# A change to a kernel

A Trainium2 kernel in Tile for eight cores. Each change is traced through the code before it is run; then its result is given, and at the end why.

## The inputs

From the reference program:

~~~python
kernel_name = 'mk_seq_postln_d1_jaxref_r8_20e676'
_drawn_inputs = setup_float32
def setup_float32(seed: int=0):
    np.random.seed(seed)
    _w = jnp.asarray
    def _L0_attn_setup():
        import jax, jax.numpy as jnp
        import numpy as np
        N_HEAD = 32
        ROPE_BASE = 10000.0
        def _rope_cos_sin(T, n_elem, dtype):
            theta = 1.0 / ROPE_BASE ** (jnp.arange(0, n_elem, 2, dtype=dtype) / n_elem)
            seq_idx = jnp.arange(T, dtype=dtype)
            idx_theta = jnp.outer(seq_idx, theta)
            idx_theta2 = jnp.concatenate([idx_theta, idx_theta], axis=-1)
            return (jnp.cos(idx_theta2), jnp.sin(idx_theta2))
        def _apply_rope(x, cos, sin):
            d2 = x.shape[-1] // 2
            rot = jnp.concatenate([-x[..., d2:], x[..., :d2]], axis=-1)
            return x * cos + rot * sin
        key = jax.random.key(0)
        k1, k2, k3, k4 = jax.random.split(key, 4)
        B, T, C = (1, 256, 512)
        s_in = 1.0 / np.sqrt(C)
        return {'x': jax.random.normal(k1, (B, T, C), jnp.float32), 'w_attn': jax.random.normal(k2, (3 * C, C), jnp.float32) * s_in, 'w_proj': jax.random.normal(k3, (C, C), jnp.float32) * s_in, 'adapter_wte': jax.random.normal(k4, (10, C), jnp.float32), 'gating': jnp.ones((1,), jnp.float32)}
    _L0_attn_in = _L0_attn_setup()
    def _L0_ffn_setup():
        import jax, jax.numpy as jnp
        import numpy as np
        TOP_K = 2
        SCALING = 32.0 / 64.0
        key = jax.random.key(0)
        ks = jax.random.split(key, 6)
        Bsz, S, Din, Dout, R, E = (4, 256, 512, 512, 64, 16)
        x = jax.random.normal(ks[0], (Bsz, S, Din), dtype=jnp.float32)
        base_w = jax.random.normal(ks[1], (Dout, Din), dtype=jnp.float32) * 0.02
        base_b = jax.random.normal(ks[2], (Dout,), dtype=jnp.float32) * 0.02
        A = jax.random.normal(ks[3], (R, Din), dtype=jnp.float32) * (1.0 / np.sqrt(Din))
        B = jax.random.normal(ks[4], (E, Dout, R), dtype=jnp.float32) * 0.02
        router_w = jax.random.normal(ks[5], (E, Din), dtype=jnp.float32) * 0.02
        return {'x': x, 'base_w': base_w, 'base_b': base_b, 'A': A, 'B': B, 'router_w': router_w}
    _L0_ffn_in = _L0_ffn_setup()
    _d = {'L0_attn_x': _L0_attn_in['x'], 'L0_attn_w_attn': _L0_attn_in['w_attn'], 'L0_attn_w_proj': _L0_attn_in['w_proj'], 'L0_attn_adapter_wte': _L0_attn_in['adapter_wte'], 'L0_attn_gating': _L0_attn_in['gating'], 'L0_ffn_base_w': _L0_ffn_in['base_w'], 'L0_ffn_base_b': _L0_ffn_in['base_b'], 'L0_ffn_A': _L0_ffn_in['A'], 'L0_ffn_B': _L0_ffn_in['B'], 'L0_ffn_router_w': _L0_ffn_in['router_w']}
    _x0 = _d['L0_attn_x']
    _d['L0_attn_x'] = jax.random.normal(jax.random.fold_in(jax.random.key(0), 1), (2, 1024, 512), dtype=_x0.dtype)
    del _x0
    return _d
def setup_float32(seed=0):
    import zlib
    import numpy as np
    out = dict(_drawn_inputs(seed))
    spreads = {}
    factors = {'L0_ffn_base_b': 3.179}
    for name, (base, spread) in spreads.items():
        noise = np.random.default_rng([zlib.crc32(name.encode()), seed]).standard_normal(out[name].shape)
        drawn = base * np.exp(spread * noise) if base else spread * noise
        out[name] = jnp.asarray(drawn.astype(out[name].dtype))
    for name, factor in factors.items():
        out[name] = (out[name] * factor).astype(out[name].dtype)
    return out
def setup_inputs():
    return {k: jnp.asarray(v).astype(jnp.bfloat16) for k, v in setup_float32(0).items()}
~~~

## The kernel

This version passes the check below.

~~~python
import numpy as np
import ml_dtypes
import concourse.bass as bass
from concourse import mybir
from concourse.libnrt import (
    PhysicalAddress,
    get_dma_mask_from_physical,
    logical_to_physical_core_id,
)
BF = mybir.dt.bfloat16
F32 = mybir.dt.float32
I32 = mybir.dt.int32
U32 = mybir.dt.uint32
AF = mybir.ActivationFunctionType
ALU = mybir.AluOpType
AX = mybir.AxisListType
ET = mybir.EngineType
GROUPS = [list(range(8))]
BLOCKS = [(0, 512), (512, 512)]
CHUNKS = [(0, 512, 0), (512, 512, 1)]
LIMIT = 280.0 * 280.0
NEG = -1.0e30
WARM = 8
KEEP = 2
def input_shard_spec():
    return {"L0_attn_x": ("core_a", None, None)}
def _np_bf(a):
    return np.ascontiguousarray(a).astype(ml_dtypes.bfloat16)
def _constants():
    eye = np.eye(128, dtype=np.float32)
    rot = np.zeros((128, 256), np.float32)
    for h in range(8):
        for d in range(16):
            rot[16 * h + d, 32 * h + d] = 1.0
            if d < 8:
                rot[16 * h + d + 8, 32 * h + 16 + d] = -1.0
            else:
                rot[16 * h + d - 8, 32 * h + 16 + d] = 1.0
    dupsum = np.zeros((128, 128), np.float32)
    sumonly = np.zeros((128, 128), np.float32)
    duptop = np.zeros((128, 128), np.float32)
    for j in range(4):
        for d in range(16):
            for s in (0, 16):
                for t in (0, 16):
                    dupsum[32 * j + d + s, 32 * j + d + t] = 1.0
                sumonly[32 * j + d + s, 32 * j + d] = 1.0
                duptop[32 * j + d, 32 * j + d + s] = 1.0
    ones32 = np.zeros((128, 32), np.float32)
    for j in range(4):
        ones32[32 * j : 32 * j + 32, 8 * j : 8 * j + 8] = 1.0
    kk, qq = np.meshgrid(np.arange(128), np.arange(128), indexing="ij")
    mneg = np.where(kk > qq, NEG, 0.0)
    early = np.concatenate([eye, rot, dupsum, ones32, 0.5 * ones32], axis=1)
    selv = np.zeros((2, 128, 128), np.float32)
    for g in range(2):
        for j in range(4):
            for d in range(16):
                selv[g, 32 * j + d, 16 * (4 * g + j) + d] = 1.0
    lsel = np.zeros((2, 128, 8), np.float32)
    for g in range(2):
        for j in range(4):
            lsel[g, 32 * j + 16, 4 * g + j] = 1.0
    amask = np.zeros((128, 4), np.float32)
    for j in range(4):
        amask[32 * j : 32 * j + 32, j] = 1.0
    vmask = np.zeros((128, 128), np.float32)
    for h in range(8):
        vmask[10 * h : 10 * h + 10, 16 * h : 16 * h + 16] = 1.0
    late = np.concatenate(
        [selv[0], selv[1], lsel[0], lsel[1], amask, vmask, duptop, sumonly, mneg], axis=1
    )
    theta = 1.0 / 10000.0 ** (np.arange(0, 16, 2) / 16.0)
    ang = np.outer(np.arange(1024), theta)
    ang = np.concatenate([ang, ang], axis=1)
    tab = np.concatenate([np.cos(ang).T, np.sin(ang).T], axis=0)
    tab = np.concatenate([tab] * 4, axis=0)
    f = np.zeros((128, 21), np.float32)
    f[:, 0] = 1e-5
    f[:, 1] = ((np.arange(128) % 32) < 16).astype(np.float32)
    f[:, 2] = ((np.arange(128) % 32) == 16).astype(np.float32)
    f[:, 3] = ((np.arange(128) % 32) == 17).astype(np.float32)
    f[:, 4:20] = np.arange(16)[None, :]
    f[:, 20] = f[:, 3] * NEG
    return _np_bf(early), _np_bf(late), _np_bf(tab), f
def kernel(tc, ins, outs):
    nc = tc.nc
    with tc.sbuf_pool(name="sb", bufs=1) as pool, tc.sbuf_pool(name="rot", bufs=2) as rot, tc.psum_pool(
        name="ps", bufs=1
    ) as pp:
        with tc.manual_schedule(engines={ET.PE, ET.Activation, ET.DVE, ET.Pool, ET.SP}):
            _body(tc, nc, ins, outs, pool, rot, pp)
class Lane:
    def __init__(self, *gens):
        self.q = list(gens)
        self.kind = None
    def add(self, *gens):
        self.q.extend(gens)
    def _next(self):
        while self.q:
            try:
                self.kind = next(self.q[0])
                return
            except StopIteration:
                self.q.pop(0)
                self.kind = None
    def early(self):
        if self.kind == "A":
            self._next()
    def step(self):
        if self.kind != "A":
            self._next()
    def drain(self):
        while self.q:
            self._next()
def _body(tc, nc, ins, outs, pool, rot, pp):
    PE, ACT, DVE, PO, SP = nc.tensor, nc.scalar, nc.vector, nc.gpsimd, nc.sync
    c_early, c_late, c_tab, c_f = _constants()
    NE, NL = c_early.shape[1], c_late.shape[1]
    d_early = nc.inline_tensor(c_early, name="c_early")
    d_late = nc.inline_tensor(c_late, name="c_late")
    d_tab = nc.inline_tensor(c_tab, name="c_tab")
    d_f = nc.inline_tensor(c_f, name="c_f")
    d_mbig = nc.inline_tensor(
        _np_bf(np.where(np.arange(896)[None, :] - 384 > np.arange(128)[:, None], NEG, 0.0)), name="c_mbig"
    )
    x = ins["L0_attn_x"]
    w = ins["L0_attn_w_attn"]
    NC = len(CHUNKS)
    cst = pool.tile([128, NE], BF, name="cst")
    cl = pool.tile([128, NL], BF, name="cl")
    tab = pool.tile([128, 1024], BF, name="tab")
    mbig = pool.tile([128, 896], BF, name="mbig")
    cf = pool.tile([128, 21], F32, name="cf")
    xt = pool.tile([128, 8, 512], BF, name="xt")
    wn = pool.tile([128, 3, 512], BF, name="wn")
    wte = pool.tile([10, 512], BF, name="wte")
    gat = pool.tile([128, 1], BF, name="gat")
    xres = pool.tile([128, NC, 512], BF, name="xres")
    w2n = pool.tile([128, 4, 128], BF, name="w2n")
    bn = pool.tile([128, 4, 2, 64], BF, name="bn")
    arn = pool.tile([128, 512], BF, name="arn")
    rtn = pool.tile([16, 512], BF, name="rtn")
    biasb = pool.tile([128, 512], BF, name="biasb")
    SP.dma_start(out=cst[:], in_=d_early[:, :])
    for i in range(2):
        (ACT if i == 0 else SP).dma_start(out=xt[:, 2 * i : 2 * i + 2, :],
                                          in_=x[0, 256 * i : 256 * i + 256, :].rearrange("(t p) c -> p t c", p=128))
    pid_s = nc.partition_id(engines=[ET.SP, ET.Activation, ET.DVE])
    hg = pid_s % 4
    ACT.dma_start(
        out=wn[:],
        in_=w.rearrange("(s o) c -> o s c", s=3)[bass.ds(hg * 128, 128), :, :],
    )
    ACT.dma_start(out=tab[:], in_=d_tab[:, :])
    ACT.dma_start(out=cf[:], in_=d_f[:, :])
    SP.dma_start(out=wte[:], in_=ins["L0_attn_adapter_wte"][:, :])
    SP.dma_start(out=cl[:], in_=d_late[:, :])
    SP.dma_start(out=xt[:, 4:8, :], in_=x[0, 512:1024, :].rearrange("(t p) c -> p t c", p=128))
    SP.dma_start(out=gat[:], in_=ins["L0_attn_gating"][:].partition_broadcast(128))
    col = bass.ds(hg * 128, 128)
    with tc.If(pid_s < 4) as cmp:
        SP.dma_start(out=w2n[:], in_=ins["L0_attn_w_proj"].rearrange("(t p) c -> p t c", p=128)[:, :, col])
    with cmp.Else():
        SP.dma_start(out=w2n[:], in_=ins["L0_ffn_base_w"].rearrange("(t p) c -> p t c", p=128)[:, :, col])
    for e in range(2):
        SP.dma_start(
            out=bn[:, :, e, :],
            in_=ins["L0_ffn_B"][bass.ds(pid_s * 2 + e, 1), :, :].rearrange("e (t p) r -> p (e t) r", p=128),
        )
    SP.dma_start(out=arn[0:64, :], in_=ins["L0_ffn_A"][:, :])
    SP.dma_start(out=arn[64:128, :], in_=ins["L0_ffn_A"][:, :])
    SP.dma_start(out=rtn[:], in_=ins["L0_ffn_router_w"][:, :])
    for ci, (c0, cn, _) in enumerate(CHUNKS):
        T = cn // 4
        SP.dma_start(out=xres[:T, ci, :], in_=x[0, bass.ds(hg * T + c0, T), :])
    ident = cst[:, 0:128]
    o = 128
    rotm = cst[:, o : o + 256]; o += 256
    dupsum = cst[:, o : o + 128]; o += 128
    ones_q = cst[:, o : o + 32]; o += 32
    ones_k = cst[:, o : o + 32]; o += 32
    selv = [cl[:, 0:128], cl[:, 128:256]]
    lsel = [cl[:, 256:264], cl[:, 264:272]]
    o = 272
    amask = cl[:, o : o + 4]; o += 4
    vmask = cl[:, o : o + 128]; o += 128
    duptop = cl[:, o : o + 128]; o += 128
    sumonly = cl[:, o : o + 128]; o += 128
    mneg = cl[:, o : o + 128]; o += 128
    eps = cf[:, 0:1]
    mcol = cf[:, 1:2]
    ocol = cf[:, 2:3]
    hcol = cf[:, 3:4]
    hbig = cf[:, 20:21]
    iota16 = cf[:, 4:20]
    warm = pool.tile([128, 1], F32, name="warm")
    wz = pool.tile([128, 512], BF, name="wz")
    DVE.memset(warm[:], 1.0)
    DVE.memset(wz[:], 0.0)
    ACT.preload_act_table_set("natural_log_exp_and_others")
    xT = pool.tile([128, 4, 1024], BF, name="xT")
    wqT = pool.tile([128, 4, 256], BF, name="wqT")
    wkT = pool.tile([128, 4, 256], BF, name="wkT")
    wvT = pool.tile([128, 4, 128], BF, name="wvT")
    qa = [pool.tile([128, 1024], BF, name=f"qa{g}") for g in range(2)]
    ka = [pool.tile([128, 1024], BF, name=f"ka{g}") for g in range(2)]
    kd = [pool.tile([128, 1024], BF, name=f"kd{g}") for g in range(2)]
    odiag = [pool.tile([128, 1024], BF, name=f"odiag{g}") for g in range(2)]
    for g in range(2):
        PO.memset(odiag[g][:], 0.0)
    vaug = pool.tile([128, 8, 8, 32], BF, name="vaug")
    PO.memset(vaug[:, :, :, 16:32], 1.0)
    nmax = pool.tile([128, 1], F32, name="nmax")
    PO.memset(nmax[:], 0.0)
    acol = [pool.tile([128, 1], F32, name=f"acol{b}") for b in range(2)]
    for b in range(2):
        PO.memset(acol[b][:], 1.0)
    SP.dma_start(out=mbig[:], in_=d_mbig[:, :])
    SP.dma_start(out=biasb[:], in_=ins["L0_ffn_base_b"][:].partition_broadcast(128))
    wteT = pool.tile([128, 4, 8, 10], BF, name="wteT")
    akb = [[pool.tile([128, 4, 10], BF, name=f"akb{b}{g}") for g in range(2)] for b in range(2)]
    avb = pool.tile([80, 128], BF, name="avb")
    oa = pool.tile([128, 1024], BF, name="oa")
    wsh = pool.tile([128, 1024], BF, name="wsh")
    wall = pool.tile([128, 8, 1024], BF, name="wall")
    AT = pool.tile([128, 4, 128], BF, name="AT")
    RT = pool.tile([128, 4, 16], BF, name="RT")
    gbuf = [pool.tile([128, 8, 512], BF, name=f"gbuf{c}") for c in range(NC)]
    ysend = [pool.tile([128, 8, cn // 4], BF, name=f"ysend{c}") for c, (_, cn, _) in enumerate(CHUNKS)]
    yrecv = [pool.tile([128, 8, cn // 4], BF, name=f"yrecv{c}") for c, (_, cn, _) in enumerate(CHUNKS)]
    for gb in gbuf:
        PO.memset(gb[:], 0.0)
    wpT = lambda i: wall[:, i, 0:512]
    bwT = lambda i: wall[:, 4 + i, 0:512]
    BT = lambda p: wall[:, p, 512:1024]
    slots = {"a": 0, "b": 1, "f": 2, "n": 0}
    def at(bank, cols, dtype, name):
        n = cols if dtype == F32 else 2 * cols
        return pp.tile([128, n], dtype, name=f"{name}{bank}{'' if dtype == F32 else 'h'}", offset=bank * 2048)
    def mt(dtype=F32):
        return at(7, 512, dtype, "m")
    def ot(dtype=F32):
        return at(6, 512, dtype, "o")
    def st(dtype=F32):
        slots["n"] = (slots["n"] + 1) % 3
        return at(2 * slots["n"], 1024, dtype, "s")
    def f0(dtype=F32):
        return at(2 * slots["f"], 512, dtype, "f")
    def f1(dtype=F32):
        return at(2 * slots["f"] + 1, 512, dtype, "f")
    def warmup(n, al=None):
        t = (al or mt)()
        for _ in range(n):
            PE.matmul(t[:, 0:512], lhsT=wz[:, 0:128], rhs=wz[:], start=True, stop=True)
    def prep_w():
        for s, dst in ((1, wkT), (0, wqT)):
            t = st()
            for kt in range(4):
                PE.matmul(t[:, kt * 256 : kt * 256 + 256], lhsT=wn[:, s, kt * 128 : kt * 128 + 128],
                          rhs=rotm, start=True, stop=True)
            DVE.tensor_copy(dst[:, 0:2, :].rearrange("p a b -> p (a b)"), t[:, 0:512])
            ACT.copy(dst[:, 2:4, :].rearrange("p a b -> p (a b)"), t[:, 512:1024])
    def prep_wv(al):
        t = al(BF)
        for kt in range(4):
            PE.transpose(t[:, kt * 128 : kt * 128 + 128], wn[:, 2, kt * 128 : kt * 128 + 128], ident)
        DVE.tensor_copy(wvT[:].rearrange("p a b -> p (a b)"), t[:, 0:512])
    def xtrans(bi, al, act):
        c0, cn = BLOCKS[bi]
        t0 = c0 // 128
        for half in range(2):
            t = al(BF)
            tt = t[:, 0:1024].rearrange("p (k i c) -> p k i c", k=4, i=2)
            for i in range(2):
                for kt in range(4):
                    PE.transpose(tt[:, kt, i, :], xt[:, t0 + 2 * half + i, kt * 128 : kt * 128 + 128], ident)
            dst = xT[:, :, c0 + 256 * half : c0 + 256 * half + 256]
            src = tt.rearrange("p k i c -> p k (i c)")
            if act == 2:
                ACT.copy(dst, src)
            elif act:
                ACT.copy(dst[:, 2:4], src[:, 2:4])
                DVE.tensor_copy(dst[:, 0:2], src[:, 0:2])
            else:
                DVE.tensor_copy(dst, src)
            yield
    flags = {}
    def proj_qk(bi, al, al2, first):
        c0, cn = BLOCKS[bi]
        sq = [rot.tile([128, 512], BF, name=f"sq{i}") for i in range(4)]
        kc = [rot.tile([128, 512], BF, name=f"kc{g}") for g in range(2)]
        def raw(wT, dst, off, g, s):
            t = al()
            for kt in range(4):
                PE.matmul(t[:, 0:cn], lhsT=wT[:, kt, g * 128 : g * 128 + 128],
                          rhs=xT[:, kt, c0 : c0 + cn], start=kt == 0, stop=kt == 3)
            if first:
                ACT.activation(s[:, 0:cn], t[:, 0:cn], AF.Square)
            DVE.tensor_tensor(out=dst[:, off : off + cn], in0=t[:, 0:cn], in1=tab[:, c0 : c0 + cn], op=ALU.mult)
            if not first:
                DVE.tensor_tensor(out=s[:, 0:cn], in0=dst[:, off : off + cn], in1=dst[:, off : off + cn], op=ALU.mult)
        def fold(g):
            t = al2()
            PE.matmul(t[:, 0:cn], lhsT=dupsum, rhs=kc[g][:, 0:cn], start=True, stop=True)
            if first:
                ACT.copy(ka[g][:, c0 : c0 + cn], t[:, 0:cn])
                DVE.tensor_copy(kd[g][:, c0 : c0 + cn], t[:, 0:cn])
            else:
                DVE.tensor_copy(ka[g][:, c0 : c0 + cn], t[:, 0:cn])
                PO.tensor_copy(kd[g][:, c0 : c0 + cn], ka[g][:, c0 : c0 + cn])
        raw(wkT, kc[0], 0, 0, sq[2])
        yield
        raw(wkT, kc[1], 0, 1, sq[3])
        fold(0)
        yield
        raw(wqT, qa[0], c0, 0, sq[0])
        fold(1)
        yield
        raw(wqT, qa[1], c0, 1, sq[1])
        yield
        o = ones_k if first else ones_q
        return sq, o, o
    def vproj(bi, al, act=False):
        c0, cn = BLOCKS[bi]
        t0, nt = c0 // 128, cn // 128
        t = al()
        for i in range(nt):
            for kt in range(4):
                PE.matmul(t[:, i * 128 : i * 128 + 128], lhsT=xT[:, kt, c0 + i * 128 : c0 + i * 128 + 128],
                          rhs=wvT[:, kt, :], start=kt == 0, stop=kt == 3)
        (ACT.copy if act else DVE.tensor_copy)(vaug[:, t0 : t0 + nt, :, 0:16], t[:, 0:cn].rearrange("p (t h d) -> p t h d", t=nt, h=8))
        yield
    def bound(bi, al, sqs):
        sq, oq, ok = sqs
        c0, cn = BLOCKS[bi]
        DVE.memset(nmax[0:64, :], 0.0)
        t = al()
        for i in range(4):
            PE.matmul(t[32 * i : 32 * i + 32, 0:cn], lhsT=oq if i < 2 else ok, rhs=sq[i][:, 0:cn], start=True, stop=True)
        mx = rot.tile([128, 1], F32, name="mx")
        DVE.tensor_reduce(out=mx[:], in_=t[:, 0:cn], axis=AX.X, op=ALU.max)
        nb = rot.tile([128, 1], BF, name="nb")
        DVE.tensor_tensor(out=nb[:], in0=nmax[:], in1=mx[:], op=ALU.max)
        DVE.tensor_copy(nmax[:], nb[:])
        yield
        t = al(BF)
        PE.transpose(t[0:1, 0:128], nb[:], ident)
        m2 = rot.tile([1, 2], F32, name="m2")
        DVE.tensor_reduce(out=m2[:], in_=t[0:1, 0:128].rearrange("p (a b) -> p a b", a=2), axis=AX.X, op=ALU.max)
        flag = rot.tile([1, 1], I32, name="flag")
        DVE.tensor_scalar(out=flag[:], in0=m2[:, 0:1], scalar1=m2[:, 1:2], scalar2=LIMIT, op0=ALU.mult, op1=ALU.is_gt)
        if bi:
            DVE.tensor_tensor(out=flag[:], in0=flag[:], in1=flags[bi - 1][:], op=ALU.max)
        flags[bi] = flag
        yield
    def adapter_prep(mt):
        t = mt(BF)
        for kt in range(4):
            PE.transpose(t[:, kt * 10 : kt * 10 + 10], wte[:, kt * 128 : kt * 128 + 128], ident[0:10, 0:10])
        DVE.tensor_copy(wteT[:], t[:, 0:40].rearrange("p (k a) -> p k a", k=4).unsqueeze(2).to_broadcast([128, 4, 8, 10]))
        gatf = pool.tile([128, 1], F32, name="gatf")
        DVE.tensor_copy(gatf[:], gat[:])
        yield
        t = mt()
        for g in range(2):
            for kt in range(4):
                PE.matmul(t[:, g * 10 : g * 10 + 10], lhsT=wkT[:, kt, g * 128 : g * 128 + 128],
                          rhs=wteT[:, kt, 0, :], start=kt == 0, stop=kt == 3)
        for kt in range(4):
            PE.matmul(t[0:80, 128:256], lhsT=wteT[:, kt, :, :].rearrange("p a b -> p (a b)"), rhs=wvT[:, kt, :],
                      start=kt == 0, stop=kt == 3)
        akt = pool.tile([128, 20], BF, name="akt")
        DVE.tensor_copy(akt[:], t[:, 0:20])
        DVE.scalar_tensor_tensor(out=avb[:], in0=t[0:80, 128:256], scalar=gatf[0:80, :], in1=vmask[0:80, :],
                                 op0=ALU.mult, op1=ALU.mult)
        yield
        t = mt()
        PE.matmul(t[:, 0:20], lhsT=duptop, rhs=akt[:], start=True, stop=True)
        for b, g in ((0, 0), (0, 1), (1, 0), (1, 1)):
            DVE.scalar_tensor_tensor(out=akb[b][g][:], in0=t[:, g * 10 : g * 10 + 10].unsqueeze(1).to_broadcast([128, 4, 10]),
                                     scalar=acol[b][:], in1=amask.unsqueeze(2).to_broadcast([128, 4, 10]),
                                     op0=ALU.mult, op1=ALU.mult)
        yield
    def adapter_block(bi, mt, evac=False):
        c0, cn = BLOCKS[bi]
        t0, nt = c0 // 128, cn // 128
        t = mt()
        pa = rot.tile([128, 4, 8, 10], F32, name="pa")
        mx = rot.tile([128, 4, 8], F32, name="amx")
        for i in range(nt):
            for g in range(2):
                PE.matmul(t[:, i * 80 + g * 40 : i * 80 + g * 40 + 40],
                          lhsT=qa[g][:, c0 + i * 128 : c0 + i * 128 + 128],
                          rhs=akb[bi][g][:].rearrange("p a b -> p (a b)"), start=True, stop=True)
        v = t[:, 0 : nt * 80].rearrange("p (t h k) -> p t h k", t=nt, h=8)
        if evac:
            DVE.tensor_copy(pa[:, 0:nt], v)
            v = pa[:, 0:nt]
            yield
        DVE.tensor_reduce(out=mx[:, 0:nt], in_=v, axis=AX.X, op=ALU.max)
        DVE.tensor_tensor(out=pa[:, 0:nt], in0=v, in1=mx[:, 0:nt].unsqueeze(3).to_broadcast([128, nt, 8, 10]), op=ALU.subtract)
        yield "A"
        pe_ = rot.tile([128, 4, 8, 10], BF, name="pe_")
        ACT.activation(pe_[:, 0:nt].rearrange("p t h k -> p (t h k)"), pa[:, 0:nt].rearrange("p t h k -> p (t h k)"),
                       AF.Exp, scale=1.0 / float(np.sqrt(512.0)))
        yield
        sm = rot.tile([128, 4, 8], F32, name="asm")
        DVE.tensor_reduce(out=sm[:, 0:nt], in_=pe_[:, 0:nt], axis=AX.X, op=ALU.add)
        DVE.reciprocal(sm[:, 0:nt], sm[:, 0:nt])
        pn = rot.tile([128, 4, 8, 10], BF, name="pn")
        DVE.tensor_tensor(out=pn[:, 0:nt], in0=pe_[:, 0:nt], in1=sm[:, 0:nt].unsqueeze(3).to_broadcast([128, nt, 8, 10]), op=ALU.mult)
        yield
        t = mt(BF)
        for i in range(nt):
            PE.transpose(t[0:80, i * 128 : i * 128 + 128], pn[:, i].rearrange("p h k -> p (h k)"), ident)
        paT = rot.tile([80, 512], BF, name="paT")
        DVE.tensor_copy(paT[:, 0:cn], t[0:80, 0:cn])
        yield
        t = mt()
        PE.matmul(t[:, 0:cn], lhsT=avb[:], rhs=paT[:, 0:cn], start=True, stop=True)
        DVE.tensor_copy(oa[:, c0 : c0 + cn], t[:, 0:cn])
        oadone.add(bi)
        yield
    def wprep(mt):
        t = mt(BF)
        for ot in range(4):
            PE.transpose(t[:, ot * 128 : ot * 128 + 128], w2n[:, ot, :], ident)
            PE.transpose(t[:, 512 + ot * 128 : 512 + ot * 128 + 128], bn[:, ot].rearrange("p e r -> p (e r)"), ident)
        DVE.tensor_copy(wsh[:], t[:])
        with tc.collective(replica_groups=GROUPS, shared_outs=[wall[:]], sems=1, alternate_barrier_sems=True) as cc:
            (r,) = cc.sems
            inc = cc.remote_dma_broadcast_einops(wall[:], wsh[:], remote_sem=r, repeat="R p f -> S p R f")
            cc.wait_inc(r, inc, acquire=[wall[:]])
        yield
        t = mt(BF)
        for it in range(4):
            PE.transpose(t[:, it * 128 : it * 128 + 128], arn[:, it * 128 : it * 128 + 128], ident)
        for it in range(4):
            PE.transpose(t[:, 512 + it * 16 : 512 + it * 16 + 16], rtn[:, it * 128 : it * 128 + 128], ident[0:16, 0:16])
        DVE.tensor_copy(AT[:].rearrange("p a b -> p (a b)"), t[:, 0:512])
        DVE.tensor_copy(RT[:].rearrange("p a b -> p (a b)"), t[:, 512:576])
        yield
    def guard(bi):
        c0, cn = BLOCKS[bi]
        t0, nt = c0 // 128, cn // 128
        rv = nc.values_load(flags[bi][0:1, 0:1], skip_runtime_bounds_check_because="the flag is 0 or 1")
        with tc.If(rv > 0):
            DVE.tensor_copy(acol[bi][:], mcol)
            for g in range(2):
                t = st()
                PE.matmul(t[:, 0:cn], lhsT=sumonly, rhs=qa[g][:, c0 : c0 + cn], start=True, stop=True)
                DVE.tensor_scalar(out=qa[g][:, c0 : c0 + cn], in0=t[:, 0:cn], scalar1=hcol, scalar2=None, op0=ALU.add)
                DVE.tensor_scalar(out=ka[g][:, 0 : c0 + cn], in0=ka[g][:, 0 : c0 + cn], scalar1=mcol, scalar2=ocol,
                                  op0=ALU.mult, op1=ALU.add)
                DVE.tensor_scalar(out=kd[g][:, c0 : c0 + cn], in0=kd[g][:, c0 : c0 + cn], scalar1=0.0, scalar2=hbig,
                                  op0=ALU.mult, op1=ALU.add)
            with tc.For_i(0, nt, 1) as i:
                off = i * 128 + c0
                qi = rot.tile([128, 2, 128], BF, name="g_qi", bufs=1)
                ki = rot.tile([128, 2, 128], BF, name="g_ki", bufs=1)
                qh = rot.tile([128, 2, 4, 128], BF, name="g_qh", bufs=1)
                vi = rot.tile([128, 8, 32], BF, name="g_vi", bufs=1)
                mi = rot.tile([128, 512], BF, name="g_mi", bufs=1)
                mp = rot.tile([128, 2, 4, 32], BF, name="g_mp", bufs=1)
                mq = rot.tile([128, 1], F32, name="g_mq", bufs=1)
                am = amask.unsqueeze(2).to_broadcast([128, 4, 128])
                for g in range(2):
                    DVE.tensor_copy(qi[:, g, :], qa[g][:, bass.ds(off, 128)])
                    DVE.tensor_copy(ki[:, g, :], ka[g][:, bass.ds(off, 128)])
                    DVE.tensor_tensor(out=qh[:, g], in0=qi[:, g, :].unsqueeze(1).to_broadcast([128, 4, 128]), in1=am, op=ALU.mult)
                DVE.tensor_copy(vi[:], vaug[:, bass.ds(i + t0, 1), :, :].rearrange("p a h d -> p (a h) d"))
                DVE.tensor_copy(mi[:], mbig[:, bass.ds(384 - i * 128, 512)])
                DVE.memset(mp[:], 0.0)
                for h in range(8):
                    g, j = h // 4, h % 4
                    t = st()
                    for s in range(0, c0 + cn, 512):
                        own = s == c0
                        PE.matmul(t[:, s : s + 512], lhsT=qh[:, g, j, :], rhs=ka[g][:, s : s + 512], start=True, stop=not own)
                        if own:
                            PE.matmul(t[:, s : s + 512], lhsT=ident, rhs=mi[:], start=False, stop=True)
                    DVE.tensor_reduce(out=mq[:], in_=t[:, 0 : c0 + cn], axis=AX.X, op=ALU.max)
                    DVE.tensor_scalar(out=mp[:, g, j, 16:17], in0=mq[:], scalar1=-1.0, scalar2=None, op0=ALU.mult)
                for g in range(2):
                    t = st()
                    PE.matmul(t[:, 0:128], lhsT=ident, rhs=qi[:, g, :], start=True, stop=False)
                    PE.matmul(t[:, 0:128], lhsT=mp[:, g].rearrange("p a b -> p (a b)"), rhs=ident, start=False, stop=True)
                    DVE.tensor_copy(qi[:, g, :], t[:, 0:128])
                    DVE.tensor_copy(qa[g][:, bass.ds(off, 128)], qi[:, g, :])
                    DVE.tensor_tensor(out=qh[:, g], in0=qi[:, g, :].unsqueeze(1).to_broadcast([128, 4, 128]), in1=am, op=ALU.mult)
                    t = st()
                    PE.matmul(t[:, 0:512], lhsT=ki[:, g, :], rhs=qh[:, g].rearrange("p a b -> p (a b)"), start=True, stop=False)
                    for j in range(4):
                        PE.matmul(t[:, j * 128 : j * 128 + 128], lhsT=ident, rhs=mneg, start=False, stop=j == 3)
                    pd = rot.tile([128, 4, 128], BF, name="g_pd", bufs=1)
                    ACT.activation(pd[:].rearrange("p a b -> p (a b)"), t[:, 0:512], AF.Exp, scale=0.25)
                    t = st()
                    for j in range(4):
                        PE.matmul(t[:, j * 128 : j * 128 + 128], lhsT=vi[:, 4 * g : 4 * g + 4, :].rearrange("p a b -> p (a b)"),
                                  rhs=pd[:, j, :], start=True, stop=True)
                    for j in range(4):
                        DVE.tensor_copy(odiag[g][32 * j : 32 * j + 32, bass.ds(off, 128)],
                                        t[32 * j : 32 * j + 32, j * 128 : j * 128 + 128])
    def units(ci):
        c0, cn, _ = CHUNKS[ci]
        t0, nt = c0 // 128, cn // 128
        segs = [(t0 + i, i * 128, cn - i * 128) for i in range(nt)]
        if t0:
            segs = [(0, 0, cn)] + segs + [(kt, 0, cn) for kt in range(1, t0)]
        out, cur, used = [], [], 0
        for kt, q0, n in segs:
            while n:
                diag = kt >= t0 and q0 == (kt - t0) * 128
                m = min(128 if diag else n, 512 - used)
                cur.append((kt, q0, m, used, diag))
                q0, n, used = q0 + m, n - m, used + m
                if used == 512:
                    out.append((512, cur))
                    cur, used = [], 0
        if cur:
            out.append((used, cur))
        return out
    def idle_mm(n, t):
        for _ in range(n):
            PE.matmul(t[:, 0:512], lhsT=wz[:, 0:128], rhs=wz[:], start=False, stop=False)
    opened = [False]
    osb = {}
    oadone = set()
    obs = [None]
    pend = []
    def s_unit(ci, g, b):
        c0 = CHUNKS[ci][0]
        slots["b"], slots["f"] = slots["f"], slots["b"]
        S = [at(2 * slots["a"], 1024, F32, "s"), at(2 * slots["b"], 1024, F32, "s")]
        nseg = len(b[1])
        for i, (kt, q0, n, col, diag) in enumerate(b[1]):
            lk = kd if diag else ka
            for pr in range(2):
                for hh in range(2):
                    j = 2 * pr + hh
                    PE.matmul(S[pr][:, hh * 512 + col : hh * 512 + col + n],
                              lhsT=lk[g][32 * j : 32 * j + 32, kt * 128 : kt * 128 + 128],
                              rhs=qa[g][32 * j : 32 * j + 32, c0 + q0 : c0 + q0 + n],
                              start=i == 0, stop=i == nseg - 1, tile_position=(32 * j, 0))
        return S
    def exp_unit(S, b):
        P = [rot.tile([128, 2, 512], BF, name=f"P{pr}", bufs=4) for pr in range(2)]
        for pr in range(2):
            ACT.activation(P[pr][:, :, 0 : b[0]], S[pr][:].rearrange("p (a b) -> p a b", a=2)[:, :, 0 : b[0]],
                           AF.Exp, scale=0.25)
            for kt, q0, n, col, diag in b[1]:
                if diag:
                    v = P[pr][:, :, col : col + 128]
                    PO.affine_select(out=v, in_=v, pattern=[[0, 2], [1, 128]], base=0, channel_multiplier=-1,
                                     compare_op=ALU.is_ge, fill=0.0)
        return P
    def pv_unit(ci, g, b, P, first, last):
        cn = CHUNKS[ci][1]
        ns = len(b[1])
        opened[0] = not last
        if first:
            obs[0] = ot()
        obank = obs[0]
        for si, (kt, q0, n, col, diag) in enumerate(b[1]):
            for j in range(4):
                PE.matmul(obank[32 * j : 32 * j + 32, q0 : q0 + n], lhsT=vaug[:, kt, 4 * g + j, :],
                          rhs=P[j // 2][:, j % 2, col : col + n], start=first and si == 0, stop=last and si == ns - 1,
                          tile_position=(0, 32 * j))
        if last:
            ob = rot.tile([128, 512], BF, name=f"ob{g}")
            c0 = CHUNKS[ci][0]
            DVE.tensor_tensor(out=ob[:, 0:cn], in0=obank[:, 0:cn], in1=odiag[g][:, c0 : c0 + cn], op=ALU.add)
            osb[ci, g] = ob
    def attention(ci, lanes, flush=False):
        bl = units(ci)
        for g in range(2):
            for bi, b in enumerate(bl):
                S = s_unit(ci, g, b)
                for ln in lanes:
                    ln.early()
                P = exp_unit(S, b)
                if opened[0]:
                    idle_mm(KEEP if ci else 1, obs[0])
                for ln in lanes:
                    ln.step()
                if len(pend) > 1:
                    pv_unit(*pend.pop(0))
                pend.append((ci, g, b, P, bi == 0, bi == len(bl) - 1))
        if flush:
            while pend:
                pv_unit(*pend.pop(0))
    def normalize(ci, al, al2):
        c0, cn, _ = CHUNKS[ci]
        T = cn // 4
        nt = cn // 128
        tl = al()
        for i in range(nt):
            for g in range(2):
                PE.matmul(tl[:, i * 8 : i * 8 + 8], lhsT=osb[ci, g][:, i * 128 : i * 128 + 128], rhs=lsel[g],
                          start=g == 0, stop=g == 1)
        rl = rot.tile([128, 4, 8], F32, name="rl")
        DVE.reciprocal(rl[:, 0:nt].rearrange("p a b -> p (a b)"), tl[:, 0 : nt * 8])
        rx = rot.tile([128, 4, 8, 16], BF, name="rx")
        DVE.tensor_copy(rx[:, 0:nt], rl[:, 0:nt].unsqueeze(3).to_broadcast([128, nt, 8, 16]))
        if ci < NC - 1:
            yield
        tv = al2()
        for g in range(2):
            PE.matmul(tv[:, 0:cn], lhsT=selv[g], rhs=osb[ci, g][:, 0:cn], start=g == 0, stop=g == 1)
        yv = rot.tile([128, 512], BF, name="yv")
        (ACT.copy if ci == NC - 1 else DVE.tensor_copy)(yv[:, 0:cn], tv[:, 0:cn])
        yield
        while CHUNKS[ci][2] not in oadone:
            yield
        tr = al()
        for i in range(nt):
            PE.matmul(tr[:, i * 128 : i * 128 + 128], lhsT=rx[:, i].rearrange("p a b -> p (a b)"), rhs=ident,
                      start=True, stop=True)
        DVE.tensor_tensor(out=yv[:, 0:cn], in0=tr[:, 0:cn], in1=yv[:, 0:cn], op=ALU.mult)
        for half in range(2):
            DVE.tensor_tensor(out=ysend[ci][:, 4 * half : 4 * half + 4, :].rearrange("p a b -> p (a b)"),
                              in0=yv[:, 0:cn], in1=oa[:, c0 : c0 + cn], op=ALU.add)
        with tc.collective(replica_groups=GROUPS, shared_outs=[yrecv[ci][:]], sems=1, alternate_barrier_sems=True) as cc:
            (r,) = cc.sems
            inc = cc.remote_dma_broadcast_einops(yrecv[ci][:], ysend[ci][:].rearrange("p a b -> p (a b)"), remote_sem=r,
                                                 rearrange="R p (S t) -> S p R t")
            cc.wait_inc(r, inc, acquire=[yrecv[ci][:]])
        for _ in range(2 if ci < NC - 1 else 1):
            yield
    def layernorm(t, T, out, pre):
        st_ = rot.tile([128, 1, 6], F32, name=pre + "st")
        DVE.bn_stats(out=st_[:T, 0, :], in_=t)
        mv = rot.tile([128, 2], F32, name=pre + "mv")
        DVE.bn_aggr(out=mv[:T], in_=st_[:T])
        yield "A"
        rs = rot.tile([128, 1], F32, name=pre + "rs")
        ACT.activation(rs[:T], mv[:T, 1:2], AF.Ln, bias=eps[:T])
        ACT.activation(rs[:T], rs[:T], AF.Exp, scale=-0.5)
        yield
        DVE.tensor_scalar(out=out, in0=t, scalar1=mv[:T, 0:1], scalar2=rs[:T], op0=ALU.subtract, op1=ALU.mult)
    def tail(ci, al, sh, sh2):
        c0, cn, _ = CHUNKS[ci]
        T = cn // 4
        ys = rot.tile([128, 4, 128], BF, name="ys")
        bsel = (pid_s // 4) * 4
        DVE.tensor_copy(ys[:, :, 0:T], yrecv[ci][:, bass.ds(bsel, 4), :])
        if ci < NC - 1:
            yield
        t = al()
        PE.matmul(t[:T, 0:512], lhsT=ident[0:T, 0:T], rhs=xres[:T, ci, :], start=True, stop=False)
        if ci == NC - 1:
            idle_mm(6, t)
        for i in range(4):
            PE.matmul(t[:T, 0:512], lhsT=ys[:, i, 0:T], rhs=wpT(i), start=False, stop=i == 3)
        if ci == NC - 1:
            warmup(6, sh2)
        else:
            yield
        x1 = rot.tile([128, 512], BF, name="x1")
        yield from layernorm(t[:T, 0:512], T, x1[:T], "a")
        x1b = rot.tile([128, 512], BF, name="x1b")
        PO.tensor_tensor(out=x1b[:T], in0=x1[:T], in1=biasb[:T], op=ALU.add)
        yield
        t = sh(BF)
        for i in range(4):
            PE.transpose(t[:, i * T : i * T + T], x1[:T, i * 128 : i * 128 + 128], ident[0:T, 0:T])
        x1T = rot.tile([128, 4, 128], BF, name="x1T")
        DVE.tensor_copy(x1T[:, :, 0:T], t[:, 0 : 4 * T].rearrange("p (a b) -> p a b", a=4))
        yield
        t = sh()
        if ci == NC - 1:
            warmup(1, sh2)
        for i in range(4):
            PE.matmul(t[:T, 0:16], lhsT=x1T[:, i, 0:T], rhs=RT[:, i, :], start=i == 0, stop=i == 3)
        last = ci == NC - 1
        th = sh2() if last else t
        for i in range(4):
            PE.matmul(th[:, 128 : 128 + T], lhsT=AT[:, i, :], rhs=x1T[:, i, 0:T], start=i == 0, stop=i == 3)
        lo = t[:, 0:16]
        if not last:
            lo = rot.tile([128, 16], F32, name="lo")
            DVE.tensor_copy(lo[:T], t[:T, 0:16])
        m8 = rot.tile([128, 8], F32, name="m8")
        DVE.max(out=m8[:T], in_=lo[:T])
        i8 = rot.tile([128, 8], U32, name="i8")
        if last:
            DVE.max_index(out=i8[:T], in_max=m8[:T], in_values=lo[:T])
        nm = rot.tile([128, 1], F32, name="nm")
        DVE.tensor_scalar(out=nm[:T], in0=m8[:T, 0:1], scalar1=-1.0, scalar2=None, op0=ALU.mult)
        if ci < NC - 1:
            h2 = rot.tile([128, 128], BF, name="h2")
            DVE.tensor_copy(h2[:, 0:T], t[:, 128 : 128 + T])
        yield "A"
        ex = rot.tile([128, 16], F32, name="ex")
        zz = rot.tile([128, 1], F32, name="zz")
        ACT.activation(ex[:T], lo[:T], AF.Exp, bias=nm[:T], accum_out=zz[:T])
        if last:
            h2 = rot.tile([128, 128], BF, name="h2")
            ACT.copy(h2[:, 0:T], th[:, 128 : 128 + T])
        if not last:
            DVE.max_index(out=i8[:T], in_max=m8[:T], in_values=lo[:T])
        i2 = rot.tile([128, 2], F32, name="i2")
        DVE.tensor_copy(i2[:T], i8[:T, 0:2])
        mk = rot.tile([128, 16], F32, name="mk")
        DVE.tensor_scalar(out=mk[:T], in0=iota16[:T], scalar1=i2[:T, 0:1], scalar2=None, op0=ALU.is_equal)
        DVE.scalar_tensor_tensor(out=mk[:T], in0=iota16[:T], scalar=i2[:T, 1:2], in1=mk[:T], op0=ALU.is_equal, op1=ALU.add)
        s12 = rot.tile([128, 1], F32, name="s12")
        DVE.scalar_tensor_tensor(out=ex[:T], in0=ex[:T], scalar=1.0, in1=mk[:T], op0=ALU.mult, op1=ALU.mult,
                                 accum_out=s12[:T])
        DVE.tensor_scalar(out=zz[:T], in0=zz[:T], scalar1=1e-6, scalar2=s12[:T], op0=ALU.mult, op1=ALU.add)
        comb = rot.tile([128, 16], BF, name="comb")
        DVE.reciprocal(zz[:T], zz[:T])
        DVE.tensor_scalar(out=comb[:T], in0=ex[:T], scalar1=zz[:T], scalar2=0.5, op0=ALU.mult, op1=ALU.mult)
        mm = [(x1T[:, i, 0:T], bwT(i)) for i in range(4)] + [(ident[0:T, 0:T], x1b[:T, :])]
        tz = al()
        for i, (l, r) in enumerate(mm):
            if i == 3 and not last:
                yield
            PE.matmul(tz[:T, 0:512], lhsT=l, rhs=r, start=i == 0, stop=False)
        if last:
            idle_mm(3, tz)
        yield
        ut = rot.tile([128, 8, 128], BF, name="ut")
        for p0 in range(0, 8, 4):
            t = (sh if p0 == 0 else sh2)()
            for p in range(4):
                for e in range(2):
                    k = 2 * (p0 + p) + e
                    PE.matmul(t[64 * e : 64 * e + 64, p * T : p * T + T], lhsT=comb[:T, k : k + 1].to_broadcast([T, 64]),
                              rhs=ident[0:T, 0:T], start=True, stop=True, tile_position=(0, 64 * e))
            DVE.tensor_tensor(out=ut[:, p0 : p0 + 4, 0:T], in0=t[:, 0 : 4 * T].rearrange("p (a b) -> p a b", a=4),
                              in1=h2[:, 0:T].unsqueeze(1).to_broadcast([128, 4, T]), op=ALU.mult)
            if p0 == 0 and not last:
                yield
        if last:
            yield
            idle_mm(2, tz)
        for p in range(8):
            PE.matmul(tz[:T, 0:512], lhsT=ut[:, p, 0:T], rhs=BT(p), start=False, stop=p == 7)
            if p in (3, 7) and not last:
                yield
        t = tz
        x2 = rot.tile([128, 512], BF, name="x2")
        yield from layernorm(t[:T, 0:512], T, x2[:T], "b")
        gb = gbuf[ci]
        with tc.collective(replica_groups=GROUPS, shared_outs=[gb[:]], sems=1, alternate_barrier_sems=True) as cc:
            (r,) = cc.sems
            for arm in tc.SwitchCoreId([ET.Pool], n=128):
                rank = arm.logical % 8
                base = arm.logical - rank
                me = int(arm) % 128
                tgt = logical_to_physical_core_id(base, arm.node_id_4)
                pa = PhysicalAddress.from_phys(tgt, node_id=arm.node_id_4)
                cc.remote_dma(gb[:T, rank, :], x2[:T, :], remote_sem=r, pid=pa.pnc, routing_id=pa.rid,
                              dma_engine_mask=get_dma_mask_from_physical(me, tgt))
                if rank == 0:
                    inc = sum(
                        bin(get_dma_mask_from_physical(logical_to_physical_core_id(base + q, arm.node_id_4), tgt)).count("1")
                        for q in range(8)
                    )
                    cc.wait_inc(r, inc, acquire=[gb[:]])
        for b in range(2):
            (SP if b == 0 or ci < NC - 1 else ACT).dma_start(
                out=outs[0][b, c0 : c0 + cn, :].rearrange("(j p) c -> p j c", p=T),
                in_=gb[:T, 4 * b : 4 * b + 4, :],
            )
        yield
    def run(gen):
        while True:
            try:
                next(gen)
            except StopIteration as e:
                return e.value
    def idle(n):
        for _ in range(n):
            yield
    warmup(WARM)
    run(xtrans(0, st, 1))
    prep_w()
    sqs = run(proj_qk(0, st, st, True))
    b0 = bound(0, st, sqs)
    next(b0)
    prep_wv(mt)
    xg = xtrans(1, st, 2)
    next(xg)
    run(b0)
    run(xg)
    run(vproj(0, st, True))
    guard(0)
    def block1():
        sqs = yield from proj_qk(1, f0, f1, False)
        yield from bound(1, f0, sqs)
    la = Lane(block1())
    lb = Lane(vproj(1, mt), wprep(mt), adapter_prep(mt), adapter_block(0, mt), adapter_block(1, f1, True))
    attention(0, [la, lb])
    idle_mm(3, obs[0])
    while pend:
        pv_unit(*pend.pop(0))
    la.drain()
    lb._next()
    warmup(2, f1)
    guard(1)
    lt = Lane(normalize(0, f0, f1), tail(0, mt, f0, f1))
    attention(1, [lb, lt], flush=True)
    lb.drain()
    lb = lt
    nz = normalize(1, st, st)
    next(nz)
    next(nz)
    lb._next()
    lb._next()
    run(nz)
    lc = Lane(tail(1, ot, st, st))
    while lb.q or lc.q:
        lc._next()
        lb._next()
~~~

## The check

Each version is built for the chip and then run in the instruction-level simulator with its race detector on. The run must end, and the outputs must be finite and agree with the reference within bounds. A version can fail by a data race, a semaphore race, a deadlock, NaN or inf, wrong values, a read of memory that it has not written, or a refusal by the build. The simulator fills memory that was never written with NaN and refuses most reads of bytes that still belong to an earlier tile. Tile gives a tile its slot at its first write; tiles of one tag take their slots in the order in which the code first writes them, while other ready work may be reordered; a deadlock over slots is found when the kernel is built.

## Change 1, to the kernel above

~~~diff
--- before.py
+++ after.py
@@ -254,18 +254,19 @@
         for _ in range(n):
             PE.matmul(t[:, 0:512], lhsT=wz[:, 0:128], rhs=wz[:], start=True, stop=True)
     def prep_w():
-        for s, dst in ((1, wkT), (0, wqT)):
-            t = st()
-            for kt in range(4):
-                PE.matmul(t[:, kt * 256 : kt * 256 + 256], lhsT=wn[:, s, kt * 128 : kt * 128 + 128],
-                          rhs=rotm, start=True, stop=True)
-            DVE.tensor_copy(dst[:, 0:2, :].rearrange("p a b -> p (a b)"), t[:, 0:512])
-            ACT.copy(dst[:, 2:4, :].rearrange("p a b -> p (a b)"), t[:, 512:1024])
-    def prep_wv(al):
-        t = al(BF)
-        for kt in range(4):
-            PE.transpose(t[:, kt * 128 : kt * 128 + 128], wn[:, 2, kt * 128 : kt * 128 + 128], ident)
-        DVE.tensor_copy(wvT[:].rearrange("p a b -> p (a b)"), t[:, 0:512])
+        for s, dst, n in ((1, wkT, 4), (0, wqT, 2)):
+            for half in range(2):
+                t = at(n + half, 512, F32, "s")
+                for kt in range(2):
+                    PE.matmul(t[:, kt * 256 : kt * 256 + 256],
+                              lhsT=wn[:, s, (2 * half + kt) * 128 : (2 * half + kt) * 128 + 128],
+                              rhs=rotm, start=True, stop=True)
+                (ACT.copy if half else DVE.tensor_copy)(dst[:, 2 * half : 2 * half + 2, :].rearrange("p a b -> p (a b)"), t[:])
+            if s:
+                tv = mt(BF)
+                for kt in range(4):
+                    PE.transpose(tv[:, kt * 128 : kt * 128 + 128], wn[:, 2, kt * 128 : kt * 128 + 128], ident)
+        return tv
     def xtrans(bi, al, act):
         c0, cn = BLOCKS[bi]
         t0 = c0 // 128
@@ -277,8 +278,8 @@
                     PE.transpose(tt[:, kt, i, :], xt[:, t0 + 2 * half + i, kt * 128 : kt * 128 + 128], ident)
             dst = xT[:, :, c0 + 256 * half : c0 + 256 * half + 256]
             src = tt.rearrange("p k i c -> p k (i c)")
-            if act == 2:
-                ACT.copy(dst, src)
+            if act == 3:
+                (DVE.tensor_copy if half else ACT.copy)(dst, src)
             elif act:
                 ACT.copy(dst[:, 2:4], src[:, 2:4])
                 DVE.tensor_copy(dst[:, 0:2], src[:, 0:2])
@@ -321,6 +322,28 @@
         yield
         o = ones_k if first else ones_q
         return sq, o, o
+    def block0():
+        cn = BLOCKS[0][1]
+        sq = [rot.tile([128, 512], BF, name=f"sq{i}") for i in range(4)]
+        kc = [rot.tile([128, 512], BF, name=f"kc{g}") for g in range(2)]
+        res = []
+        for n, (wT, g, s) in enumerate(((wkT, 0, 2), (wkT, 1, 3), (wqT, 0, 0), (wqT, 1, 1))):
+            t = st()
+            for kt in range(4):
+                PE.matmul(t[:, 0:cn], lhsT=wT[:, kt, g * 128 : g * 128 + 128], rhs=xT[:, kt, 0:cn], start=kt == 0, stop=kt == 3)
+            ACT.activation(sq[s][:], t[:, 0:cn], AF.Square)
+            if n < 3:
+                DVE.tensor_tensor(out=kc[g][:] if n < 2 else qa[0][:, 0:cn], in0=t[:, 0:cn], in1=tab[:, 0:cn], op=ALU.mult)
+        for g in range(2):
+            tk = at(2 * g, 512, F32, "s")
+            PE.matmul(tk[:], lhsT=dupsum, rhs=kc[g][:], start=True, stop=True)
+            ACT.copy(ka[g][:, 0:cn], tk[:])
+            PO.tensor_copy(kd[g][:, 0:cn], ka[g][:, 0:cn])
+        b0 = bound(0, mt, (sq, ones_k, ones_k))
+        next(b0)
+        DVE.tensor_tensor(out=qa[1][:, 0:cn], in0=t[:, 0:cn], in1=tab[:, 0:cn], op=ALU.mult)
+        run(vproj(0, ot, True))
+        run(b0)
     def vproj(bi, al, act=False):
         c0, cn = BLOCKS[bi]
         t0, nt = c0 // 128, cn // 128
@@ -777,16 +800,10 @@
             yield
     warmup(WARM)
     run(xtrans(0, st, 1))
-    prep_w()
-    sqs = run(proj_qk(0, st, st, True))
-    b0 = bound(0, st, sqs)
-    next(b0)
-    prep_wv(mt)
-    xg = xtrans(1, st, 2)
-    next(xg)
-    run(b0)
-    run(xg)
-    run(vproj(0, st, True))
+    tv = prep_w()
+    ACT.copy(wvT[:].rearrange("p a b -> p (a b)"), tv[:, 0:512])
+    block0()
+    run(xtrans(1, st, 3))
     guard(0)
     def block1():
         sqs = yield from proj_qk(1, f0, f1, False)
~~~

### Trace

1. The diff, hunk by hunk.
 - `prep_w`: replaces two `st()` tiles with half tiles `at(n + half, 512, F32, "s")`, in banks 4, 5 and then 2, 3. It folds the wv transposes in, through `mt(BF)` (bank 7), and returns `tv`.
 - `prep_wv` is removed.
 - `xtrans`: the `act == 2` branch becomes `act == 3`, which puts half 0 on ACT and half 1 on DVE.
 - New `block0`: uses `sq`, `kc`, four `st()` tiles, two `tk` tiles at banks 0 and 2, `bound` on bank 7 and `vproj` on bank 6.
 - The main sequence becomes: `xtrans(0)`, `prep_w`, an ACT copy into `wvT`, `block0`, `xtrans(1, st, 3)`, `guard(0)`.

2. `prep_w` values. For s=1, half 0 covers kt 0 and 1 of `wn[:, 1, ...]`, in columns 0:256 and 256:512 of a 512-column bank; half 1 covers 256:512 of the input channels. The destinations are `dst[:, 0:2]` and `dst[:, 2:4]`, 512 elements each. This matches the old layout `t[:, kt*256 ...]`. For s=0 the banks are 2 and 3. Each matmul output is 1 KiB inside one 2 KiB bank. The values agree with the old ones.

3. Is `tv` defined and filled before it is read? The `if s` branch runs on the s=1 trip and binds `tv`, and the s=0 trip leaves it alone. Four transposes write columns 0:512 in BF, and `ACT.copy(wvT..., tv[:, 0:512])` reads exactly those. The readers of `wvT` (`vproj`, `adapter_prep`) come later in the code. ACT reading PSUM and writing bf16 to SBUF is legal for that engine. Closed.

4. Banks in `prep_w` against `xtrans(0)`. `slots["n"]` starts at 0. The two halves of `xtrans(0, st, 1)` give n=1 (bank 2) and n=2 (bank 4), as "s2h" and "s4h". `prep_w` then takes banks 4 and 5. The last reads of the bank 4 transposes are the ACT and DVE copies in `xtrans`, both written before `prep_w`, so that slot comes free without any later instruction. The same holds for bank 2. Closed by the order of the copies.

5. `xtrans` with `act == 3`: half 0 evacuates with ACT, half 1 with DVE, and each covers all of `dst`. Value 1 for block 0 still reaches `elif act`. `xT` columns 512:1024 are first read by `proj_qk(1)` and `vproj(1)`, both later. Closed.

6. `block0`, the rotation. Warm-up uses `mt` and `prep_w` calls no `st()`, so `slots["n"]` is 2 on entry.
 - trip 0: n=0, bank 0, wk group 0, to `kc[0]` and `sq[2]`.
 - trip 1: n=1, bank 2, wk group 1, to `kc[1]` and `sq[3]`.
 - trip 2: n=2, bank 4, wq group 0, to `qa[0]` and `sq[0]`.
 - trip 3: n=0 again, bank 0, wq group 1. ACT squares it into `sq[1]`, but `if n < 3` skips the DVE multiply.
 Trip 3 reuses bank 0 after trip 0's ACT square and DVE multiply, both earlier in the code. That reuse is in order.

7. The tile of trip 3 stays bound to `t` and keeps a pending reader: `DVE.tensor_tensor(out=qa[1][:, 0:cn], in0=t[:, 0:cn], ...)`, which stands after `next(b0)`. The name `t` inside `bound` is that generator's own local, so the outer `t` is still trip 3's bank 0 tile, tag "s0", covering banks 0 and 1.

8. Does `tk` touch that tile? For g=0, `tk = at(2 * g, 512, F32, "s")` is `at(0, ...)`: name "s0", offset 0, the very tag and bytes of trip 3's tile, in a pool with `bufs=1`. Its first write is `PE.matmul(tk[:], lhsT=dupsum, rhs=kc[0][:], ...)`. For the slot to be given, trip 3's tile must be released, and a release depends on all of its accessors, the late DVE multiply included.

9. Could the late multiply run before the `tk` matmul? The body sits in `tc.manual_schedule` over PE, Activation, DVE, Pool and SP, so the written order is the queue order on these engines. On DVE the multiply follows `next(b0)`, whose DVE part is `DVE.memset(nmax...)`, `DVE.tensor_reduce(out=mx[:], in_=t[:, 0:cn], ...)`, then `nb` and `nmax`. The reduce needs the four PE matmuls of `bound` into bank 7. On PE those come after both `tk` matmuls. The Trainium skill, on the VectorE queue, states strict FIFO, and in its tensor engine page that matmuls start and complete in program order.

10. The loop is therefore: PE `tk` matmul (g=0) waits for the release of trip 3's tile; the release waits for the DVE multiply into `qa[1]`; the multiply stands behind the `mx` reduce on DVE; the reduce waits for `bound`'s matmuls; these stand behind the `tk` matmul on PE. None of the five can go first. The old `raw` read each projection with DVE in the same call that wrote it, so no tile there outlived the next taker of its bank.

11. Does the second `tk` matter? g=1 is bank 2, "s2". Its earlier holders are trip 1's tile, read by ACT and DVE in trip 1, and `prep_w`'s half tiles, copied at once. No late reader there. Bank 3's "s3" tile was evacuated by ACT in `prep_w`. Only bank 0 closes a loop.

12. The other new accesses. `PO.tensor_copy(kd[g]..., ka[g]...)` is SBUF to SBUF, legal for GpSimd, after ACT's write of `ka`. `bound(0, mt, ...)` takes bank 7 after `tv` has been copied. `vproj(0, ot, True)` takes bank 6, whose first user it is. `rot` tags `sq0..3` and `kc0..1` have two buffers each, and block 1 uses the second. `flags[0]` is written by `run(b0)` before `guard(0)`. `run` is defined before `block0` is called. These hold.

13. A half tile and a full tile now share names such as "s0" and "s4" with different widths at one offset. Tags take the largest size, so this alone gives no shown failure.

14. Weighing. The values and operands are sound where traced. The bank 0 tile taken by `tk` before its predecessor's last read makes a circular wait that does not depend on timing, and slot cycles are found when the kernel is built. An overwrite giving wrong `qa[1]` would need the slot to be handed over early, which the release rule excludes. The forecast is a deadlock over the slot of "s0", unless the multiply were moved ahead of `bound`, which the manual schedule speaks against.

Verdict before the run: it deadlocks (chance of passing: 6 in 100).

### Result

The version deadlocked.

~~~text
concourse.bass_interp.DeadlockException: Deadlock detected!
Tile s0_279 (needed by I-280, InstMatmult from kernel.py::339) is waiting for a slot of tag 'offset=0 bytes=2048 bufs=1 align_bytes=32' of pool 'ps' (bufs=1); live tiles on the bytes of that tag's free slots: s0_273.
If tiles on the same bytes must be live at the same time, give one of them other bytes, for example with offset= or a larger ring window.
Core 0, ins I-281, InstTensorCopy from kernel.py::340 deadlocked waiting for instruction I-280, InstMatmult from kernel.py::339 to complete in instruction I-281
Core 0, ins I-282, InstTensorCopy from kernel.py::341 deadlocked waiting for instruction I-281, InstTensorCopy from kernel.py::340 to complete in instruction I-282
Core 0, ins I-284, InstMatmult from kernel.py::339 deadlocked waiting for instruction I-280, InstMatmult from kernel.py::339 to start in instruction I-284
Core 0, ins I-285, InstTensorCopy from kernel.py::340 deadlocked waiting for instruction I-284, InstMatmult from kernel.py::339 to complete in instruction I-285
Core 0, ins I-285, InstTensorCopy from kernel.py::340 deadlocked waiting for instruction I-281, InstTensorCopy from kernel.py::340 to start in instruction I-285
Core 0, ins I-286, InstTensorCopy from kernel.py::341 deadlocked waiting for instruction I-285, InstTensorCopy from kernel.py::340 to complete in instruction I-286
Core 0, ins I-286, InstTensorCopy from kernel.py::341 deadlocked waiting for instruction I-282, InstTensorCopy from kernel.py::341 to start in instruction I-286
Core 0, ins I-289, InstMatmult from kernel.py::363 deadlocked waiting for instruction I-284, InstMatmult from kernel.py::339 to start in instruction I-289
Core 0, ins I-290, InstMatmult from kernel.py::363 deadlocked waiting for instruction I-289, InstMatmult from kernel.py::363 to start in instruction I-290
Core 0, ins I-291, InstMatmult from kernel.py::363 deadlocked waiting for instruction I-289, InstMatmult from /op
~~~

## Trying a fix

Steps 8 to 10 found it: s0_279 is the first `tk`, first written by I-280 at line 339, and s0_273 is trip 3's projection, kept live by the late `qa[1]` multiply. I-289 at line 363 is the first of `bound`'s matmuls behind it. The message is cut.

~~~diff
--- before.py
+++ after.py
@@ -336,5 +336,5 @@
                 DVE.tensor_tensor(out=kc[g][:] if n < 2 else qa[0][:, 0:cn], in0=t[:, 0:cn], in1=tab[:, 0:cn], op=ALU.mult)
         for g in range(2):
-            tk = at(2 * g, 512, F32, "s")
+            tk = at(2 * g + 2, 512, F32, "s")
             PE.matmul(tk[:], lhsT=dupsum, rhs=kc[g][:], start=True, stop=True)
             ACT.copy(ka[g][:, 0:cn], tk[:])
~~~

The `tk` tiles move to banks 2 and 4. Trips 1 and 2 held those, and their ACT squares and DVE multiplies all stand before `bound`, so both slots come free while bank 0 keeps the late operand. `xtrans(1, st, 3)` takes banks 2 and 4 next, after the ACT copies out of `tk`. No tile is added. The remaining risk is a fault later in the start-up that this build error hid. Chance of passing: 91 in 100.

The patched version passed the check.

The run bears out the cause: with `at(2 * g + 2, 512, F32, "s")` the build ends and the check passes, so the build error hid no second fault that the check finds. The patched version was not run on a chip. The patch cures the fault and keeps the late `qa[1]` multiply. The second `tk` now waits for trip 2's readers instead of trip 1's. Moving the multiply before `next(b0)` would be another place, but undoes that line of the change.

## Why change 1 failed

By the code and the message, bytes of PSUM pass to an overlapping tile only after the last use of the tile that holds them. Under `manual_schedule` that last use must not stand, on its own queue, behind work that waits, directly or through another queue, for the new tile's first write. Here the `mx` reduce does not read `tk`; it waits for `bound`'s matmuls, which stand behind the `tk` matmul on PE. Before the change `raw` multiplied each projection in the call that wrote it, so no reader was left for later when its banks were taken again.

On a chip. The build stops while the instructions are being ordered, so no program exists and nothing reaches a chip.

The trace in hindsight. Steps 8 to 10 decided it. Step 8 is false in "the very tag and bytes": `st()` makes 1024 fp32 columns, 4096 bytes (banks 0 and 1, as step 7 says), while `tk` has 512, 2048 bytes. The message names the tag by 'offset=0 bytes=2048', so the tiles overlap without sharing a tag, and "s0" is only their name; step 7's 'tag "s0"' is wrong in the same way. Step 13's "Tags take the largest size" does not apply to them, since the printed tag includes the byte count. Step 11's list of bank 2's earlier holders leaves out the first `xtrans(0, st, 1)` half, which was copied early. Its finding that only bank 0 closes a loop fits the patched version, where bank 2 is still used by `tk`.

To carry over. When a read of a tile whose bytes are reused is moved later, list every tile placed on overlapping bytes before that read, and check whether the read, through its own queue or its operands, waits for that tile's first write or for work behind it. Compare byte ranges, not names.
